# A change to a kernel

A Trainium2 kernel in raw Bass. Each change is traced through the code before it is run; then its result is given, and at the end why.

## The inputs

From the reference program:

~~~python
kernel_name = 'mk_cond_seq_d2_seqx_r4_2eda0f'
~~~

The reference program's inputs, by name, type and shape:

~~~text
x: float32 [128, 64, 256]
itok_B_0_2: int32 [128]
itok_B_0_15: int32 [128]
L0_cond_w1_nr: float32 [256, 256]
L0_cond_b1_nr: float32 [256]
L0_cond_w2_nr: float32 [256, 256]
L0_cond_b2_nr: float32 [256]
L0_cond_w1_tsr: float32 [256, 256]
L0_cond_b1_tsr: float32 [256]
L0_cond_w2_tsr: float32 [256, 256]
L0_cond_b2_tsr: float32 [256]
L0_cond_w1_sr: float32 [256, 512]
L0_cond_b1_sr: float32 [512]
L0_cond_w2_sr: float32 [512, 256]
L0_cond_b2_sr: float32 [256]
L0_cond_w3_sr: float32 [256, 256]
L0_cond_b3_sr: float32 [256]
L0_cond_gamma: float32 [256]
L0_cond_beta: float32 [256]
L1_cond_down_W: float32 [64, 256]
L1_cond_down_b: float32 [64]
L1_cond_up_W: float32 [256, 64]
L1_cond_up_b: float32 [256]
L1_cond_expert_W: float32 [16, 64, 64]
L1_cond_expert_b: float32 [16, 64]
L1_cond_domain_emb: float32 [16, 64]
L1_cond_ln_gamma: float32 [256]
L1_cond_ln_beta: float32 [256]
~~~

## The kernel

This version passes the check below. Parts that the changes do not touch are left out, as marked.

~~~python
from contextlib import ExitStack
import concourse.bass as bass
from concourse import mybir
F32 = mybir.dt.float32
F32R = mybir.dt.float32r
I32 = mybir.dt.int32
ALU = mybir.AluOpType
ACT = mybir.ActivationFunctionType
AX = mybir.AxisListType
P = 128
EPS = 1e-5
# ... lines 12 to 23 stand in the diff
    TT = N // P
    S_MIN = B // G
    S_MAX = S_MIN + KINDS - 1
    POS = (S_MAX + 1) * G
    WIDTH = POS + 6 * G
    assert B == P and 2 * T == P and 2 * A == P and TT == 2 and KC == 2
    assert out.shape[0] == B + KINDS * (G - 1)
    with ExitStack() as ctx:
        def sb(name, shape, dt=F32):
            return ctx.enter_context(nc.sbuf_tensor(name, shape, dt))
        def ps(name, shape):
# ... lines 35 to 71 stand in the diff
        ones2 = sb("ones2", [2, P], F32R)
        seq_no = sb("seq_no", [P, 1])
        pos_no = sb("pos_no", [P, POS])
        sc = sb("sort_scratch", [P, 40])
        kind1 = sb("kind_onehot", [P, KINDS])
        start = sb("kind_start", [P, KINDS + 1])
        nslot_i = sb("kind_slots_i", [P, KINDS], I32)
        nslot_s = sb("kind_slots_s", [P, KINDS], I32)
        table_at = sb("table_at", [P, 1])
        kind_no = sb("kind_no", [P, 1])
        place = sb("place", [P, POS])
        below = sb("below", [P, POS])
        pad = sb("pad_scratch", [1, 4, POS])
        IDS = sb("ids", [1, 4, WIDTH], I32)
        BND = sb("bounds", [1, KINDS], I32)
        BE = sb("expert_const", [A + 1, TE])
        CH = sb("const_hi", [TE, H], F32R)
        CL = sb("const_lo", [TE, H], F32R)
        T1 = sb("table_hi", [P, TE * H], F32R)
        T2 = sb("table_lo", [A + 2, TE * H], F32R)
        mhalf = sb("minus_half", [P, TT])
        XF = [sb(f"x{p}", [P, G, T, KC]) for p in range(2)]
        XH = [sb(f"x_hi{p}", [P, G, T, KC], F32R) for p in range(2)]
        XL = [sb(f"x_lo{p}", [P, G, T, KC], F32R) for p in range(2)]
        h1 = sb("h1", [P, 2 * KC, N])
        h1h = sb("h1_hi", [P, 2 * KC, N], F32R)
        h1l = sb("h1_lo", [P, 2 * KC, N], F32R)
        h2 = sb("h2", [P, KC, N])
        h2h = sb("h2_hi", [P, KC, N], F32R)
        h2l = sb("h2_lo", [P, KC, N], F32R)
        ZN = sb("zn", [P, TT, H])
        YT = [sb(f"yt{p}", [P, KC, N]) for p in range(2)]
        GF = [sb(f"gelu_f{p}", [P, N]) for p in range(2)]
        S = [sb(f"stack{p}", [P, TT, 3, T], F32R) for p in range(2)]
        X2 = [sb(f"stack_hi{p}", [A + 2, TT, 3, T], F32R) for p in range(2)]
        N2 = [sb(f"n{p}", [P, TT, H]) for p in range(2)]
        O = [sb(f"o{p}", [P, TT, H]) for p in range(2)]
        ST = [[sb(f"st{n}{p}", [P, TT, 6]) for p in range(2)] for n in range(2)]
        MV = [[sb(f"mv{n}{p}", [P, TT, 2]) for p in range(2)] for n in range(2)]
        VE = [[sb(f"ve{n}{p}", [P, TT]) for p in range(2)] for n in range(2)]
        RS = [[sb(f"rs{n}{p}", [P, TT]) for p in range(2)] for n in range(2)]
        NM = [[sb(f"nm{n}{p}", [P, TT]) for p in range(2)] for n in range(2)]
        H0 = ps("ps_h0", [P, 2, N])
        H1 = ps("ps_h1", [P, 2, N])
        ZP = [ps(f"ps_z{p}", [P, TT, H]) for p in range(2)]
        TP = ps("ps_t", [P, KC, N])
# ... lines 118 to 130 stand in the diff
        s_zero_last = sem("s_zero_last")
        s_placed = sem("s_placed")
        s_weights = sem("s_weights")
        s_rank = sem("s_rank")
# ... lines 135 to 137 left out
        s_const_ps = sem("s_const_ps")
        s_ct = sem("s_ct")
        s_ct_in = sem("s_ct_in")
        s_lb = sem("s_lb")
        s_lb_low = sem("s_lb_low")
        s_fold = sem("s_fold")
        s_fold_hi = sem("s_fold_hi")
        s_fold_lo = sem("s_fold_lo")
        s_stack = sem("s_stack")
# ... lines 147 to 175 left out
        s_made = sem("s_made")
        u_ps = sem("u_ps")
        n2_act = sem("n2_act")
        o_mul = sem("o_mul")
# ... lines 180 to 194 stand in the diff
                    yield g - lag
            elif where == MAIN or g >= lag:
                yield g - lag
        def bounds(eng):
            eng.wait_ge(s_load_ids, 1)
            _, v = nc.values_load_multi_w_load_instructions(
                BND[0:1, 0:KINDS], engines=[eng.engine], min_val=0, max_val=S_MAX,
                skip_runtime_bounds_check_because="sums of counts that add up to the number of sequences")
            return v
        def four(eng, row, slot, top):
            _, v = nc.values_load_multi_w_load_instructions(
                IDS[0:1, row, bass.ds(slot * G, G)], engines=[eng.engine], min_val=0, max_val=top,
                skip_runtime_bounds_check_because="the entries are worked out from one-hot sums")
            return v
        def kind_of(eng, slot):
            _, v = nc.values_load_multi_w_load_instructions(
                IDS[0:1, 3, bass.ds(slot * G, 1)], engines=[eng.engine], min_val=0, max_val=OTHER,
                skip_runtime_bounds_check_because="the entries are worked out from one-hot sums")
            return v[0]
        def pair_cols(tile):
            return tile[:, :, 0:3:2, :]
        def flat(ap):
            return ap.rearrange("p a n -> p (a n)")
# ... lines 218 to 228 stand in the diff
                for k in range(G):
                    src = x_feat[bass.ds(ids[k], 1), :, :, :].rearrange("a p t c -> (a p) t c")
                    sp.dma_start(XF[p][:, k, :, :], src).then_inc(ld_x[p], 16)
            n_slots = bounds(sp)[OTHER]
# ... lines 233 to 240 stand in the diff
                for slot in on_slot(sp, g, 4, where, n_slots):
                    sp.wait_ge(st_out[p], 16 * G * (i - 1))
                    sp.sem_inc(out_free, 1)
                for slot in on_slot(sp, g, 3, where, n_slots):
                    q = 1 - p
                    ids = four(sp, 1, slot, out.shape[0] - 1)
                    sp.wait_ge(o_made, slot + 1)
                    for k in range(G):
                        sp.dma_start(out[bass.ds(ids[k], 1), :, :].rearrange("a t n -> (a t) n"),
                                     O[q][T * (k % 2):T * (k % 2) + T, k // 2, :]).then_inc(st_out[q], 16)
        @block.gpsimd
        def _(pool):
            pool.memset(ones[:, :], 1.0)
            pool.memset(ident[:, :], 0.0).then_inc(s_const, 1)
            pool.iota(seq_no[:, :], pattern=[[0, 1]], base=0, channel_multiplier=1,
                      allow_small_or_imprecise_dtypes=True)
            pool.iota(pos_no[:, :], pattern=[[1, POS]], base=0, channel_multiplier=0,
                      allow_small_or_imprecise_dtypes=True).then_inc(s_const, 1)
            pool.wait_ge(s_const, 2)
            pool.affine_select(out=before[:, :], in_=ones[:, :], compare_op=ALU.is_gt, fill=0.0, base=0,
                               pattern=[[1, P]], channel_multiplier=-1)
# ... lines 262 to 283 stand in the diff
                        power(1, slot, q)
                with pool.If(g < b_sr):
                    for slot in on_slot(pool, g, 0, where, n_slots):
                        low(h1l[:, 0:2, :], h1[:, 0:2, :], h1h[:, 0:2, :], h0_full, h0_lo, g)
                        low(h1l[:, 2:4, :], h1[:, 2:4, :], h1h[:, 2:4, :], h1_full, h1_lo, g)
                        last_power()
                        low(h2l[:, :, :], h2[:, :, :], h2h[:, :, :], h2_full, h2_lo, g)
                        power(0, slot, p)
                with pool.Else():
                    for slot in on_slot(pool, g, 0, where, n_slots):
                        low(h2l[:, 0, :], h2[:, 0, :], h2h[:, 0, :], h0_full, h0_lo, g)
                        low(h2l[:, 1, :], h2[:, 1, :], h2h[:, 1, :], h1_full, h1_lo, g)
                    last_power()
                    for slot in on_slot(pool, g, 0, where, n_slots):
                        power(0, slot, p)
        @block.vector
        def _(dve):
            done = [0]
            def step(ins):
                done[0] += 1
# ... lines 304 to 316 stand in the diff
            step(dve.tensor_reduce(sc[:, 4:5], kind1[:, 0:OTHER], AX.X, ALU.add))
            dve.tensor_scalar(kind1[:, OTHER:KINDS], sc[:, 4:5], -1.0, 1.0, ALU.mult, ALU.add).then_inc(s_kinds, 1)
            dve.tensor_scalar(LO, D, 0.0, None, ALU.is_lt)
            dve.tensor_scalar(HI, D, float(E), None, ALU.is_ge)
            step(dve.tensor_scalar(sc[:, 5:6], D, 0.0, float(E), ALU.max, ALU.min))
            step(dve.scalar_tensor_tensor(out=sc[:, 6:7], in0=LO, scalar=float(E), in1=sc[:, 5:6],
                                          op0=ALU.mult, op1=ALU.add))
            step(dve.tensor_tensor(sc[:, 7:8], sc[:, 6:7], HI, ALU.add))
            dve.scalar_tensor_tensor(out=sc[:, 30:31], in0=kind1[:, TSR:TSR + 1], scalar=2.0,
                                     in1=kind1[:, NR:NR + 1], op0=ALU.mult, op1=ALU.add)
            step(dve.tensor_scalar(table_at[:, :], sc[:, 7:8], float(H), None, ALU.mult))
            step(dve.scalar_tensor_tensor(out=kind_no[:, :], in0=kind1[:, OTHER:KINDS], scalar=float(OTHER),
                                          in1=sc[:, 30:31], op0=ALU.mult, op1=ALU.add))
            dve.wait_ge(s_rank, 2)
            step(dve.tensor_scalar(nslot_i[:, :], H1[:, 0, 0:KINDS], float(G - 1), None, ALU.add))
            step(dve.tensor_scalar(nslot_s[:, :], nslot_i[:, :], G.bit_length() - 1, None, ALU.arith_shift_right))
            step(dve.tensor_copy(sc[:, 8:8 + KINDS], nslot_s[:, :]))
            for k in range(KINDS):
                step(dve.tensor_tensor(start[:, k + 1:k + 2], start[:, k:k + 1], sc[:, 8 + k:9 + k], ALU.add))
            dve.tensor_copy(BND[:, :], start[0:1, 1:KINDS + 1])
            step(dve.scalar_tensor_tensor(out=sc[:, 16:16 + KINDS], in0=start[:, 0:KINDS], scalar=float(G),
                                          in1=H0[:, 0, 0:KINDS], op0=ALU.mult, op1=ALU.add))
            step(dve.tensor_tensor(sc[:, 20:20 + KINDS], sc[:, 16:16 + KINDS], kind1[:, :], ALU.mult))
            step(dve.tensor_reduce(sc[:, 24:25], sc[:, 20:20 + KINDS], AX.X, ALU.add))
            dve.wait_ge(s_const, 3)
            dve.tensor_scalar(place[:, :], pos_no[:, :], sc[:, 24:25], None, ALU.is_equal).then_inc(s_placed, 1)
# ... lines 343 to 372 stand in the diff
                dve.tensor_copy(XH[p][:, :, :, :], XF[p][:, :, :, :]).then_inc(x_hi, 1)
            def input_low(slot, p):
                dve.wait_ge(x_hi, slot + 1)
                dve.tensor_tensor(XL[p][:, :, :, :], XF[p][:, :, :, :], XH[p][:, :, :, :].bitcast(F32),
# ... lines 377 to 390 stand in the diff
                dve.tensor_tensor(T2[0:A, at], flat(bank[0:A, :, :]), T1[0:A, at].bitcast(F32),
                                  ALU.subtract).then_inc(s_fold_lo, 1)
            def statistics(n, bank, slot, p):
                for t in range(TT):
                    dve.bn_stats(ST[n][p][:, t, :], bank[:, t, :]).then_inc(stat[n], 1)
                dve.wait_ge(stat[n], 2 * TT * slot + TT)
                dve.sem_inc(stats_seen, 1)
                for t in range(TT):
                    dve.bn_aggr(MV[n][p][:, t, :], ST[n][p][:, t, :]).then_inc(stat[n], 1)
                dve.wait_ge(stat[n], 2 * TT * slot + 2 * TT)
                dve.tensor_scalar(VE[n][p][:, :], MV[n][p][:, :, 1], EPS, None, ALU.add).then_inc(var[n], 1)
            def minus_mean(n, slot, p):
                dve.wait_ge(rstd[n], slot + 1)
                dve.scalar_tensor_tensor(out=NM[n][p][:, :], in0=MV[n][p][:, :, 0], scalar=-1.0, in1=RS[n][p][:, :],
# ... lines 405 to 411 stand in the diff
                    lo = pair_cols(S[p])[A:P]
                    dve.tensor_tensor(lo, GF[p][A:P, :].rearrange("p (a b t) -> p a b t", a=TT, b=2),
                                      lo.bitcast(F32), ALU.subtract)
                    dve.tensor_copy(pair_cols(X2[p])[0:A], pair_cols(S[p])[0:A].bitcast(F32)).then_inc(s_made, 1)
                for slot in on_slot(dve, g, 3, where, n_slots):
                    minus_mean(1, slot, q)
                for slot in on_slot(dve, g, 0, where, n_slots):
                    dve.wait_ge(z_ps, slot + 1)
                    statistics(0, ZP[p], slot, p)
                for slot in on_slot(dve, g, 3, where, n_slots):
# ... lines 422 to 424 left out
                for slot in on_slot(dve, g, 0, where, n_slots):
                    minus_mean(0, slot, p)
                for slot in on_slot(dve, g, 3, where, n_slots):
                    dve.wait_ge(o_mul, slot + 1)
                    dve.tensor_tensor(O[q][:, :, :], O[q][:, :, :], both(1), ALU.add).then_inc(o_made, 1)
                for slot in on_slot(dve, g, 2, where, n_slots):
                    dve.wait_ge(u_ps, slot + 1)
                    statistics(1, UP[p], slot, p)
                if where == HEAD and g == -1:
                    input_high(1, 0, 1)
                    input_low(1, 1)
                else:
                    for slot in on_slot(dve, g, -2, where, n_slots):
# ... lines 438 to 470 stand in the diff
                for dst, ready in ((high, high_ready), (full, full_ready)):
                    for m in range(n):
                        ins = act.activation(dst[:, m, :], src[m], ACT.Gelu, bias=COL[:, bass.ds(col + m, 1)])
                    ins.then_inc(ready, 1)
            def normalise(n, dst, bank, slot, p, ready):
                act.wait_ge(nmr[n], slot + 1)
                for t in range(TT):
# ... lines 478 to 484 stand in the diff
                        act.wait_ge(h2_ps, g + 1)
                        gelu(h2[:, :, :], h2h[:, :, :], [ZP[p][:, 0, :], ZP[p][:, 1, :]], COL_B2_SR, h2_hi, h2_full)
                for slot in on_slot(act, g, 3, where, n_slots):
                    normalise(1, N2[q], UP[q], slot, q, n2_act)
                for slot in on_slot(act, g, 1, where, n_slots):
                    act.wait_ge(t_ps, slot + 1)
                    for c in range(KC):
                        ins = act.activation(YT[q][:, c, :], TP[:, c, :], ACT.Identity,
                                             bias=COL[:, COL_BETA1 + c:COL_BETA1 + c + 1],
                                             scale=COL[:, COL_G1 + c:COL_G1 + c + 1])
                    ins.then_inc(yt_act, 1)
                with act.If(g + 1 < b_sr):
# ... lines 497 to 500 left out
                with act.Else():
                    for slot in on_slot(act, g, -1, where, n_slots):
# ... lines 503 to 507 left out
                for slot in on_slot(act, g, 1, where, n_slots):
                    act.wait_ge(d_ps, slot + 1)
                    src = DP[:, 0:N].rearrange("p (a b t) -> p a b t", a=TT, b=2)
                    act.activation(pair_cols(S[q]), src, ACT.Gelu, bias=COL[:, COL_DOWN_B:COL_DOWN_B + 1])
                    act.activation(GF[q][A:P, :], DP[A:P, 0:N], ACT.Gelu,
# ... lines 513 to 518 stand in the diff
            pe.wait_ge(s_kinds, 1)
            pe.matmul(H0[:, 0, 0:KINDS], before[:, :], kind1[:, :], start=True, stop=True).then_inc(s_rank, 1)
            pe.matmul(H1[:, 0, 0:KINDS], ones[:, :], kind1[:, :], start=True, stop=True).then_inc(s_rank, 1)
            pe.wait_ge(s_placed, 2)
# ... lines 523 to 556 stand in the diff
            def residual(bank, source):
                for t in range(TT):
                    for c in range(KC):
                        ins = pe.matmul(bank[:, t, c * P:(c + 1) * P], source(t, c), ident[:, :],
                                        start=(t == 0 and c == 0), stop=False,
                                        is_transpose=True)
                return ins
# ... lines 564 to 566 left out
            def input_tile(p):
                return lambda t, c: flat(XF[p][:, 2 * t:2 * t + 2, :, c])
            def last_layer(kind, highs, lows, p):
                residual(ZP[p], lambda t, c: flat(XF[p][:, 2 * t:2 * t + 2, :, c])).then_inc(x_used, 1)
# ... lines 571 to 587 stand in the diff
                if where == HEAD and slot == 0:
                    pe.wait_ge(s_ct, 1)
                pe.wait_ge(zn_act, slot + 1)
                for c in range(KC):
                    for t in range(TT):
                        ins = pe.transpose(TP[:, c, t * P:(t + 1) * P], ZN[:, t, c * P:(c + 1) * P], ident[:, :])
                ins.then_inc(t_ps, 1)
            def expert(slot, p, where):
                at = four(pe, 2, slot, (TE - 1) * H)
                if where == HEAD and slot == 0:
                    pe.wait_ge(s_ct_in, 32)
                    pe.wait_ge(s_fold_lo, TE // 2)
                    pe.wait_ge(s_stack, 2)
                if where != HEAD or slot >= 2:
                    pe.wait_ge(n2_act, slot - 1)
                residual(UP[p], lambda t, c: YT[p][:, c, t * P:(t + 1) * P])
                pe.wait_ge(s_made, slot + 1)
                for t in range(TT):
                    for d in range(2):
                        for stack, table in ((S[p], T1), (X2[p], T2)):
                            ins = pe.matmul(UP[p][:, t, :], flat(stack[:, t, :, :])[:, d * T:d * T + P],
                                            table[:, bass.ds(at[2 * t + d], H)], start=False,
                                            stop=(table is T2 and t == TT - 1 and d == 1))
                ins.then_inc(u_ps, 1)
            def adapter(g, p, where):
                for slot in on_slot(pe, g, 1, where, n_slots):
# ... lines 614 to 625 stand in the diff
                    pe.wait_ge(zn_act, g - 1)
                for half, (high, low) in enumerate(((h0_hi, h0_lo), (h1_hi, h1_lo))):
                    chunks = (2 * half, 2 * half + 1)
# ... lines 629 to 650 stand in the diff
                        pe.wait_ge(h0_hi, g + 1)
                        pe.wait_ge(h1_hi, g + 1)
                    def lows():
                        pe.wait_ge(h0_lo, g + 1)
                        pe.wait_ge(h1_lo, g + 1)
                    last_layer(kind, highs, lows, p)
                adapter(g, p, where)
# ... lines 658 to 668 stand in the diff
                    pe.wait_ge(s_zero_last, 1)
                if where == HEAD and g == 1:
                    for name in W:
# ... lines 672 to 685 stand in the diff
                        by_next_kind(g, q, where, lambda: finish_other(g, p, where))
# ... lines 687 to 695 stand in the diff
    from concourse.bass_utils import run_bass_kernel_spmd as run
    v = {k: np.ascontiguousarray(a) for k, a in inputs.items()}
    x = v["x"]
# ... lines 699 to 724 stand in the diff
    for name, a in data.items():
        a = np.ascontiguousarray(a)
        arrays[f"in_{name}"] = a
        args.append(nc.dram_tensor(f"in_{name}", a.shape, mybir.dt.from_np(a.dtype), kind="ExternalInput").ap())
    args.append(nc.dram_tensor("out_0", (B + PADDING, T, H), F32, kind="ExternalOutput").ap())
    conditioned_layers(nc, *args)
    r = run(nc, [arrays], core_ids=[0])
    return r.results[0]["out_0"][:B]
~~~

## The check

Each version is built for the chip and then run in the instruction-level simulator with its race detector on. The run must end, and the outputs must be finite and agree with the reference within bounds. A version can fail by a data race, a semaphore race, a deadlock, NaN or inf, wrong values, a read of memory that it has not written, or a refusal by the build. The simulator fills memory that was never written with NaN and refuses most reads of bytes that still belong to an earlier tile.

## Change 1, to the kernel above

~~~diff
--- before.py
+++ after.py
@@ -12,12 +12,11 @@
 SR, NR, TSR, OTHER = range(4)
 KINDS = 4
 COL_B2_SR, COL_B1_NR, COL_B1_TSR, COL_B1_SR, COL_G1, COL_BETA1, COL_DOWN_B, COLS = 0, 2, 4, 6, 10, 12, 14, 15
-def conditioned_layers(nc, x_feat, cond, dom, w1_nr, w2_nr, w1_tsr, w2_tsr, w1_sr, w2_sr, w3_sr,
-                       cols, last_b, gain2, down_t, up_b1, expert_t, expert_b_t, emb_t, out):
+def conditioned_layers(nc, x_feat, cond_dom, w1_sr, w2_sr, w1_two, last_w, last_b, per_feature, per_unit, out):
     B, _, T, KC = x_feat.shape
     H = KC * P
-    A = down_t.shape[-1]
-    E = expert_t.shape[1]
+    A = per_unit.shape[0] - 1
+    E = (per_unit.shape[1] - H) // (2 + 2 * A)
     TE = E + 2
     G = 4
     N = G * T
@@ -35,37 +34,25 @@
             return ctx.enter_context(nc.psum_tensor(name, shape, F32))
         def sem(name):
             return ctx.enter_context(nc.semaphore(name))
-        W_DRAM = {"w1_sr": w1_sr, "w2_sr": w2_sr, "w3_sr": w3_sr, "w1_nr": w1_nr, "w2_nr": w2_nr,
-                  "w1_tsr": w1_tsr, "w2_tsr": w2_tsr}
-        LAST = {"w3_sr": SR, "w2_nr": NR, "w2_tsr": TSR}
-        W, WH, WL = {}, {}, {}
-        for name, w in W_DRAM.items():
-            if name in LAST:
-                continue
-            shape = [P, w.shape[0] // P, w.shape[1]]
-            W[name] = sb(name + "_sb", shape)[:, :, :]
-            WH[name] = sb(name + "_hi", shape, F32R)[:, :, :]
-            WL[name] = sb(name + "_lo", shape, F32R)[:, :, :]
-        last_f = sb("last_sb", [P, KINDS, KC, H])
-        last_hi = sb("last_hi", [P, KINDS * KC * H], F32R)
-        last_lo = sb("last_lo", [P, KINDS * KC * H], F32R)
-        for name, kind in LAST.items():
-            at = slice(kind * KC * H, (kind + 1) * KC * H)
-            W[name] = last_f[:, kind, :, :]
-            WH[name] = last_hi[:, at].rearrange("p (c n) -> p c n", c=KC)
-            WL[name] = last_lo[:, at].rearrange("p (c n) -> p c n", c=KC)
-        COL = sb("col_sb", [P, COLS])
+        W_DRAM = {"w1_sr": w1_sr, "w2_sr": w2_sr, "last": last_w, "w1_two": w1_two}
+        W_COLS = {name: w.shape[1] for name, w in W_DRAM.items()}
+        LW = KC * H
+        W = {n: sb(n + "_sb", [P, c]) for n, c in W_COLS.items()}
+        WH = {n: sb(n + "_hi", [P, c + LW * (n == "last")], F32R) for n, c in W_COLS.items()}
+        WL = {n: sb(n + "_lo", [P, c + LW * (n == "last")], F32R) for n, c in W_COLS.items()}
+        FEAT = sb("per_feature_sb", [P, COLS + KC * 2 * A + 2 * H])
+        COL = FEAT[:, 0:COLS]
+        DD = FEAT[:, COLS:COLS + KC * 2 * A].rearrange("p (c m) -> p c m", c=KC)
+        G2 = FEAT[:, COLS + KC * 2 * A:].rearrange("p (v n) -> p v n", v=2)
+        UNIT = sb("per_unit_sb", [A + 1, H + 2 * E + TE * 2 * A])
+        UPB = UNIT[:, 0:H]
+        EB = UNIT[0:A, H:H + E]
+        EM = UNIT[0:A, H + E:H + 2 * E]
+        EXP = UNIT[0:A, H + 2 * E:].rearrange("p (e m) -> p e m", e=TE)
         LB = sb("last_b_sb", [1, KINDS, TT, H])
         LBH = sb("last_b_hi", [2, KINDS * TT * H], F32R)
         LBL = sb("last_b_lo", [1, KINDS * TT * H], F32R)
-        G2 = sb("gain2_sb", [P, 2, H])
-        DD = sb("down_dup", [P, KC, 2, A])
-        UPB = sb("up_b_sb", [A + 1, H])
-        EXP = sb("expert_sb", [A, TE, 2, A])
-        EB = sb("expert_b_sb", [A, E])
-        EM = sb("emb_sb", [A, E])
-        CONDI = sb("cond_i", [P, 1], I32)
-        DOMI = sb("dom_i", [P, 1], I32)
+        IDI = sb("ids_i", [P, 2], I32)
         ident = sb("ident", [P, P])
         before = sb("before", [P, P])
         ones = sb("ones", [P, P])
@@ -118,13 +105,12 @@
         DP = ps("ps_d", [P, 2 * N])
         UP = [ps(f"ps_u{p}", [P, TT, H]) for p in range(2)]
         s_ids_in = sem("s_ids_in")
-        s_col_in = sem("s_col_in")
+        s_feat_in = sem("s_feat_in")
         s_lb_in = sem("s_lb_in")
-        s_g2_in = sem("s_g2_in")
         s_w_in = {n: sem("in_" + n) for n in W}
         s_wh = {n: sem("hi_" + n) for n in W}
         s_wl = {n: sem("lo_" + n) for n in W}
-        s_e_in = sem("s_e_in")
+        s_unit_in = sem("s_unit_in")
         s_const = sem("s_const")
         s_prep = sem("s_prep")
         s_kinds = sem("s_kinds")
@@ -180,15 +166,22 @@
         o_made = sem("o_made")
         HEAD, MAIN, TAIL = "head", "main", "tail"
         HEAD_STEPS = 4
+        PAIRS = 3
+        assert 3 * PAIRS * 2 == TE
         TAIL_START = S_MIN - S_MIN % 2 - 2
         LAST_STEP = S_MAX + 4
-        def steps(eng):
+        def steps(eng, n_slots, last_lag):
             for g in range(-1, HEAD_STEPS):
                 yield g, g // 2, g % 2, HEAD
-            for first, last, where in ((HEAD_STEPS, TAIL_START, MAIN), (TAIL_START, LAST_STEP + 1, TAIL)):
-                with eng.Fori(first // 2, last // 2) as i:
-                    for p in range(2):
-                        yield 2 * i + p, i, p, where
+            with eng.Fori(HEAD_STEPS // 2, TAIL_START // 2) as i:
+                for p in range(2):
+                    yield 2 * i + p, i, p, MAIN
+            with eng.Fori(TAIL_START // 2, (LAST_STEP + 1) // 2) as i:
+                for p in range(2):
+                    with eng.If(2 * i + p < n_slots + last_lag):
+                        yield 2 * i + p, i, p, TAIL
+        def pairs(where, g):
+            return range(PAIRS * (g + 1), PAIRS * (g + 2)) if where == HEAD and g < 2 else ()
         def on_slot(eng, g, lag, where, n_slots):
             if where == TAIL:
                 with eng.If(g < n_slots + lag):
@@ -218,11 +211,9 @@
         block = ctx.enter_context(nc.Block())
         @block.sync
         def _(sp):
-            sp.dma_start(CONDI[:, :], cond).then_inc(s_ids_in, 16)
-            sp.dma_start(DOMI[:, :], dom).then_inc(s_ids_in, 16)
+            sp.dma_start(IDI[:, :], cond_dom).then_inc(s_ids_in, 16)
             for name in W:
-                sp.dma_start(W[name],
-                             W_DRAM[name].rearrange("(c p) n -> p c n", p=P)).then_inc(s_w_in[name], 16)
+                sp.dma_start(W[name][:, :], W_DRAM[name]).then_inc(s_w_in[name], 16)
             def load(slot, p, tile_free):
                 ids = four(sp, 0, slot, B - 1)
                 tile_free()
@@ -233,8 +224,13 @@
             for p in range(2):
                 load(p, p, lambda: None)
             sp.sem_inc(out_free, 2)
+            sp.wait_ge(s_lb, 1)
+            sp.dma_start(LBH[1:2, :].bitcast(F32), LBL[:, :].bitcast(F32)).then_inc(s_lb_low, 16)
+            sp.wait_ge(s_ct, 1)
+            sp.dma_start(T2[A:A + 1, :].bitcast(F32), CH[:, :].bitcast(F32)).then_inc(s_ct_in, 16)
+            sp.dma_start(T2[A + 1:A + 2, :].bitcast(F32), CL[:, :].bitcast(F32)).then_inc(s_ct_in, 16)
             sp.wait_ge(s_ids, 1)
-            for g, i, p, where in steps(sp):
+            for g, i, p, where in steps(sp, n_slots, 4):
                 if not (where == HEAD and g < 0):
                     for slot in on_slot(sp, g, -2, where, n_slots):
                         load(slot, p, lambda: sp.wait_ge(x_used, g + 1))
@@ -262,22 +258,19 @@
             pool.affine_select(out=ident[:, :], in_=ident[:, :], compare_op=ALU.not_equal, fill=1.0, base=0,
                                pattern=[[-1, P]], channel_multiplier=1)
             pool.memset(mhalf[:, :], -0.5).then_inc(s_const, 1)
-            def low_half(name):
+            for name in W:
+                cut = slice(0, W_COLS[name])
                 pool.wait_ge(s_wh[name], 1)
-                pool.tensor_tensor(WL[name], W[name], WH[name].bitcast(F32),
+                pool.tensor_tensor(WL[name][:, cut], W[name][:, :], WH[name][:, cut].bitcast(F32),
                                    ALU.subtract).then_inc(s_wl[name], 1)
-            low_half("w1_sr")
-            n_slots_all = bounds(pool)
-            b_sr, n_slots = n_slots_all[SR], n_slots_all[OTHER]
-            for name in ("w2_sr", "w3_sr", "w1_nr", "w2_nr", "w1_tsr", "w2_tsr"):
-                low_half(name)
+            b_sr, _, _, n_slots = bounds(pool)
             def low(dst, full, high, made, ready, g):
                 pool.wait_ge(made, g + 1)
                 pool.tensor_tensor(dst, full, high.bitcast(F32), ALU.subtract).then_inc(ready, 1)
             def power(n, slot, p):
                 pool.wait_ge(var[n], slot + 1)
                 pool.tensor_tensor(RS[n][p][:, :], VE[n][p][:, :], mhalf[:, :], ALU.pow).then_inc(rstd[n], 1)
-            for g, i, p, where in steps(pool):
+            for g, i, p, where in steps(pool, n_slots, 3):
                 q = 1 - p
                 def last_power():
                     for slot in on_slot(pool, g, 3, where, n_slots):
@@ -304,13 +297,19 @@
                 ins.then_inc(s_prep, 1)
                 dve.wait_ge(s_prep, done[0])
             C, D, LO, HI = sc[:, 0:1], sc[:, 1:2], sc[:, 2:3], sc[:, 3:4]
-            for half in (last_hi, last_lo):
-                ins = dve.memset(half[:, OTHER * KC * H:].bitcast(F32), 0.0)
+            for half in (WH["last"], WL["last"]):
+                ins = dve.memset(half[:, OTHER * LW:].bitcast(F32), 0.0)
             ins.then_inc(s_zero_last, 1)
+            for p in range(2):
+                dve.memset(S[p][:, :, :, :].bitcast(F32), 0.0)
+                step(dve.memset(X2[p][:, :, :, :].bitcast(F32), 0.0))
+                dve.memset(X2[p][A:A + 2, :, 0:3:2, :].bitcast(F32), 1.0).then_inc(s_stack, 1)
+            dve.memset(BE[A:A + 1, :], 1.0)
+            dve.memset(ones2[:, :].bitcast(F32), 1.0)
+            dve.memset(LB[:, OTHER, :, :], 0.0)
             dve.memset(start[:, 0:1], 0.0)
-            dve.wait_ge(s_ids_in, 32)
-            step(dve.tensor_copy(C, CONDI[:, :]))
-            dve.tensor_copy(D, DOMI[:, :])
+            dve.wait_ge(s_ids_in, 16)
+            step(dve.tensor_copy(sc[:, 0:2], IDI[:, :]))
             dve.tensor_scalar(kind1[:, SR:SR + 1], C, 2.0, None, ALU.is_equal)
             dve.tensor_scalar(kind1[:, NR:NR + 1], C, 0.0, None, ALU.is_equal)
             step(dve.tensor_scalar(kind1[:, TSR:TSR + 1], C, 1.0, None, ALU.is_equal))
@@ -343,30 +342,22 @@
             dve.tensor_scalar(below[:, :], pos_no[:, :], sc[:, 24:25], None, ALU.is_gt).then_inc(s_placed, 1)
             dve.wait_ge(s_ids_ps, 1)
             dve.tensor_copy(IDS[:, 0, 0:POS], ZP[0][0:1, 0, 0:POS]).then_inc(s_load_ids, 1)
+            dve.wait_ge(s_unit_in, 16)
+            dve.tensor_tensor(BE[0:A, 0:E], EB, EM, ALU.add)
+            dve.tensor_copy(BE[0:A, E:E + 1], EM[:, 0:1])
+            dve.tensor_copy(BE[0:A, E + 1:E + 2], EM[:, E - 1:E])
+            for e in (E, E + 1):
+                for d in range(2):
+                    last = dve.tensor_copy(EXP[:, e, d * A:(d + 1) * A], ident[0:A, 0:A])
+            last.then_inc(s_weights, 1)
             dve.wait_ge(s_ids_ps, 2)
             step(dve.tensor_scalar(pad[:, 0, :], H1[0:1, 1, 0:POS], -1.0, float(B), ALU.mult, ALU.add))
             step(dve.tensor_tensor(pad[:, 1, :], pad[:, 0, :], pos_no[0:1, :], ALU.add))
             step(dve.tensor_tensor(pad[:, 2, :], DP[0:1, 0:POS], pad[:, 1, :], ALU.mult))
             step(dve.tensor_tensor(pad[:, 3, :], pad[:, 1, :], pad[:, 2, :], ALU.subtract))
             step(dve.tensor_tensor(IDS[:, 1, 0:POS], ZP[0][0:1, 0, 0:POS], pad[:, 3, :], ALU.add))
-            dve.tensor_copy(IDS[:, 3, 0:POS], TP[0:1, 1, 0:POS])
+            dve.tensor_copy(IDS[:, 3, 0:POS], ZP[1][0:1, 0, 0:POS])
             dve.tensor_copy(IDS[:, 2, 0:POS], H0[0:1, 1, 0:POS]).then_inc(s_ids, 1)
-            dve.wait_ge(s_e_in, 80)
-            dve.tensor_tensor(BE[0:A, 0:E], EB[:, :], EM[:, :], ALU.add)
-            dve.tensor_copy(BE[0:A, E:E + 1], EM[:, 0:1])
-            dve.tensor_copy(BE[0:A, E + 1:E + 2], EM[:, E - 1:E])
-            dve.memset(BE[A:A + 1, :], 1.0)
-            for e in (E, E + 1):
-                for d in range(2):
-                    last = dve.tensor_copy(EXP[:, e, d, :], ident[0:A, 0:A])
-            last.then_inc(s_weights, 1)
-            dve.wait_ge(s_lb_in, 32)
-            dve.memset(ones2[:, :].bitcast(F32), 1.0)
-            lb = LB[:, :, :, :].rearrange("p k t n -> p (k t n)")
-            step(dve.memset(LB[:, OTHER, :, :], 0.0))
-            step(dve.tensor_copy(LBH[0:1, :], lb))
-            dve.tensor_tensor(LBL[:, :], lb, LBH[0:1, :].bitcast(F32),
-                              ALU.subtract).then_inc(s_lb, 1)
             n_slots = bounds(dve)[OTHER]
             def input_high(slot, i, p):
                 dve.wait_ge(ld_x[p], 16 * G * (i + 1))
@@ -377,14 +368,14 @@
                                   ALU.subtract).then_inc(x_lo, 1)
             input_high(0, 0, 0)
             input_low(0, 0)
+            dve.wait_ge(s_lb_in, 16)
+            lb = LB[:, :, :, :].rearrange("p k t n -> p (k t n)")
+            step(dve.tensor_copy(LBH[0:1, :], lb))
+            dve.tensor_tensor(LBL[:, :], lb, LBH[0:1, :].bitcast(F32), ALU.subtract).then_inc(s_lb, 1)
             dve.wait_ge(s_const_ps, 1)
             step(dve.tensor_copy(CH[:, :], TP[0:TE, 0, :]))
             dve.tensor_tensor(CL[:, :], TP[0:TE, 0, :], CH[:, :].bitcast(F32), ALU.subtract).then_inc(s_ct, 1)
-            for p in range(2):
-                step(dve.memset(S[p][:, :, :, :].bitcast(F32), 0.0))
-                step(dve.memset(X2[p][:, :, :, :].bitcast(F32), 0.0))
-                dve.memset(X2[p][A:A + 2, :, 0:3:2, :].bitcast(F32), 1.0).then_inc(s_stack, 1)
-            for j in range(TE // 2):
+            def table_low(j):
                 bank = UP[j % 2]
                 at = slice(2 * H * j, 2 * H * (j + 1))
                 dve.wait_ge(s_fold_hi, j + 1)
@@ -405,7 +396,7 @@
                                          op0=ALU.mult, op1=ALU.mult).then_inc(nmr[n], 1)
             def both(row):
                 return G2[:, row, :].unsqueeze(1).to_broadcast([P, TT, H])
-            for g, i, p, where in steps(dve):
+            for g, i, p, where in steps(dve, n_slots, 3):
                 q = 1 - p
                 for slot in on_slot(dve, g, 2, where, n_slots):
                     dve.wait_ge(g_act, slot + 1)
@@ -438,33 +429,21 @@
                         input_high(slot, i + 1, p)
                     for slot in on_slot(dve, g, -2, where, n_slots):
                         input_low(slot, p)
+                for j in pairs(where, g):
+                    table_low(j)
         @block.scalar
         def _(act):
-            for d in range(2):
-                act.dma_start(EXP[:, 0:E, d, :], expert_t).then_inc(s_e_in, 16)
-            for dst, src in ((UPB[:, :], up_b1), (EB[:, :], expert_b_t), (EM[:, :], emb_t)):
-                act.dma_start(dst, src).then_inc(s_e_in, 16)
-            act.dma_start(COL[:, :], cols).then_inc(s_col_in, 16)
-            for t in range(TT):
-                act.dma_start(LB[:, 0:OTHER, t, :], last_b).then_inc(s_lb_in, 16)
-            for d in range(2):
-                act.dma_start(DD[:, :, d, :], down_t).then_inc(s_col_in, 16)
-            act.dma_start(G2[:, :, :], gain2.partition_broadcast(P)).then_inc(s_g2_in, 16)
-            def high_half(name):
+            act.dma_start(UNIT[:, 0:per_unit.shape[1]], per_unit).then_inc(s_unit_in, 16)
+            act.dma_start(FEAT[:, :], per_feature).then_inc(s_feat_in, 16)
+            act.dma_start(LB[:, 0:OTHER, :, :], last_b).then_inc(s_lb_in, 16)
+            for name in W:
                 act.wait_ge(s_w_in[name], 16)
-                act.copy(WH[name], W[name]).then_inc(s_wh[name], 1)
-            for name in W:
-                high_half(name)
-            for j in range(TE // 2):
+                act.copy(WH[name][:, 0:W_COLS[name]], W[name][:, :]).then_inc(s_wh[name], 1)
+            def table_high(j):
                 bank = UP[j % 2]
                 act.wait_ge(s_fold, j + 1)
                 act.copy(T1[:, 2 * H * j:2 * H * (j + 1)], flat(bank[:, :, :])).then_inc(s_fold_hi, 1)
-            act.wait_ge(s_lb, 1)
-            act.dma_start(LBH[1:2, :].bitcast(F32), LBL[:, :].bitcast(F32)).then_inc(s_lb_low, 16)
-            act.wait_ge(s_ct, 1)
-            act.dma_start(T2[A:A + 1, :].bitcast(F32), CH[:, :].bitcast(F32)).then_inc(s_ct_in, 16)
-            act.dma_start(T2[A + 1:A + 2, :].bitcast(F32), CL[:, :].bitcast(F32)).then_inc(s_ct_in, 16)
-            act.wait_ge(s_col_in, 48)
+            act.wait_ge(s_feat_in, 16)
             b_sr, b_nr, b_tsr, n_slots = bounds(act)
             def gelu(full, high, src, col, high_ready, full_ready):
                 n = len(src)
@@ -478,7 +457,7 @@
                     ins = act.activation(dst[:, t, :], bank[:, t, :], ACT.Identity, bias=NM[n][p][:, t:t + 1],
                                          scale=RS[n][p][:, t:t + 1])
                 ins.then_inc(ready, 1)
-            for g, i, p, where in steps(act):
+            for g, i, p, where in steps(act, n_slots, 3):
                 q = 1 - p
                 for slot in on_slot(act, g, 0, where, n_slots):
                     with act.If(g < b_sr):
@@ -513,6 +492,8 @@
                                    bias=COL[A:P, COL_DOWN_B:COL_DOWN_B + 1]).then_inc(g_act, 1)
                 for slot in on_slot(act, g, 0, where, n_slots):
                     normalise(0, ZN, ZP[p], slot, p, zn_act)
+                for j in pairs(where, g):
+                    table_high(j)
         @block.tensor
         def _(pe):
             pe.wait_ge(s_const, 3)
@@ -523,34 +504,35 @@
             pe.matmul(ZP[0][0:1, 0, 0:POS], seq_no[:, :], place[:, :], start=True, stop=True).then_inc(s_ids_ps, 1)
             pe.matmul(DP[0:1, 0:POS], ones[:, 0:1], place[:, :], start=True, stop=True)
             pe.matmul(H0[0:1, 1, 0:POS], table_at[:, :], place[:, :], start=True, stop=True)
-            pe.matmul(TP[0:1, 1, 0:POS], kind_no[:, :], place[:, :], start=True, stop=True)
+            pe.matmul(ZP[1][0:1, 0, 0:POS], kind_no[:, :], place[:, :], start=True, stop=True)
             pe.matmul(H1[0:1, 1, 0:POS], ones[:, 0:1], below[:, :], start=True, stop=True).then_inc(s_ids_ps, 1)
             pe.wait_ge(s_weights, 1)
-            pe.matmul(TP[0:TE, 0, :], BE[:, :], UPB[:, :], start=True, stop=True).then_inc(s_const_ps, 1)
-            for j in range(TE // 2):
-                bank = UP[j % 2]
-                if j >= 2:
-                    pe.wait_ge(s_fold_lo, j - 1)
-                for e in range(2):
-                    ins = pe.matmul(bank[:, e, :], flat(EXP[:, 2 * j + e, :, :]), UPB[0:A, :], start=True, stop=True)
-                ins.then_inc(s_fold, 1)
+            pe.matmul(TP[0:TE, 0, :], BE[:, :], UPB, start=True, stop=True).then_inc(s_const_ps, 1)
             pe.wait_ge(s_ids, 1)
             b_sr, b_nr, b_tsr, n_slots = bounds(pe)
             def products(out_ap, lhs, rhs, first, last):
                 for n, (a, b) in enumerate(((0, 0), (0, 1), (1, 0))):
                     ins = pe.matmul(out_ap, lhs[a], rhs[b], start=first and n == 0, stop=last and n == 2)
                 return ins
-            def weight(name, c, cut):
-                return WH[name][:, c, cut], WL[name][:, c, cut]
+            def table_pair(j):
+                bank = UP[j % 2]
+                if j >= 2:
+                    pe.wait_ge(s_fold_lo, j - 1)
+                for e in range(2):
+                    ins = pe.matmul(bank[:, e, :], EXP[:, 2 * j + e, :], UPB[0:A, :], start=True, stop=True)
+                ins.then_inc(s_fold, 1)
+            def weight(name, row, width, c, m):
+                at = slice((row + c) * width + m * P, (row + c) * width + (m + 1) * P)
+                return WH[name][:, at], WL[name][:, at]
             def weights_ready(where, slot, *names):
                 if where == HEAD and slot < 2:
                     for name in names:
                         pe.wait_ge(s_wl[name], 1)
-            def first_layer(name, g, p, per_bank):
+            def first_layer(name, row, g, p, per_bank):
                 for m in range(2 * per_bank):
                     bank, ready = ((H0, h0_ps), (H1, h1_ps))[m // per_bank]
                     for c in range(KC):
-                        ins = products(bank[:, m % per_bank, :], weight(name, c, slice(m * P, (m + 1) * P)),
+                        ins = products(bank[:, m % per_bank, :], weight(name, row, 2 * per_bank * P, c, m),
                                        (flat(XH[p][:, :, :, c]), flat(XL[p][:, :, :, c])), c == 0, c == KC - 1)
                     if m % per_bank == per_bank - 1:
                         ins.then_inc(ready, 1)
@@ -571,17 +553,17 @@
                 pe.matmul(flat(ZP[p][:, :, :]), ones2[:, :], LBH[:, bass.ds(kind * (TT * H), TT * H)],
                           start=False, stop=False)
                 def rows(half, c):
-                    return half[:, bass.ds(kind * (KC * H) + c * H, H)]
+                    return half[:, bass.ds(kind * LW + c * H, H)]
                 highs()
                 for t in range(TT):
                     for c in range(KC):
-                        for half in (last_hi, last_lo):
+                        for half in (WH["last"], WL["last"]):
                             pe.matmul(ZP[p][:, t, :], h2h[:, c, t * P:(t + 1) * P], rows(half, c),
                                       start=False, stop=False)
                 lows()
                 for t in range(TT):
                     for c in range(KC):
-                        ins = pe.matmul(ZP[p][:, t, :], h2l[:, c, t * P:(t + 1) * P], rows(last_hi, c),
+                        ins = pe.matmul(ZP[p][:, t, :], h2l[:, c, t * P:(t + 1) * P], rows(WH["last"], c),
                                         start=False, stop=(t == TT - 1 and c == KC - 1))
                 ins.then_inc(z_ps, 1)
             def transposes(slot, where):
@@ -614,12 +596,12 @@
                     transposes(slot, where)
                 for slot in on_slot(pe, g, 2, where, n_slots):
                     expert(slot, p, where)
-            def start_layer_0(name, g, q, per_bank, where):
+            def start_layer_0(name, row, g, q, per_bank, where):
                 for slot in on_slot(pe, g, -1, where, n_slots):
                     weights_ready(where, g + 1, name)
                     pe.wait_ge(x_hi, g + 2)
                     pe.wait_ge(x_lo, g + 2)
-                    first_layer(name, g, q, per_bank)
+                    first_layer(name, row, g, q, per_bank)
             def finish_sr(g, p, where):
                 weights_ready(where, g, "w2_sr")
                 if where != HEAD or g >= 2:
@@ -629,22 +611,22 @@
                     pe.wait_ge(high, g + 1)
                     for m in range(KC):
                         for c in chunks:
-                            for n, w in enumerate(weight("w2_sr", c, slice(m * P, (m + 1) * P))):
+                            for n, w in enumerate(weight("w2_sr", 0, H, c, m)):
                                 pe.matmul(ZP[p][:, m, :], w, h1h[:, c, :], start=(m == c == n == 0), stop=False)
                     pe.wait_ge(low, g + 1)
                     for m in range(KC):
                         for c in chunks:
-                            ins = pe.matmul(ZP[p][:, m, :], WH["w2_sr"][:, c, m * P:(m + 1) * P], h1l[:, c, :],
+                            ins = pe.matmul(ZP[p][:, m, :], weight("w2_sr", 0, H, c, m)[0], h1l[:, c, :],
                                             start=False, stop=(m == KC - 1 and c == 2 * KC - 1))
                 ins.then_inc(h2_ps, 1)
                 adapter(g, p, where)
-                weights_ready(where, g, "w3_sr")
+                weights_ready(where, g, "last")
                 pe.wait_ge(h2_full, g + 1)
                 last_layer(SR, lambda: None, lambda: pe.wait_ge(h2_lo, g + 1), p)
             def finish_other(g, p, where):
                 for slot in on_slot(pe, g, 0, where, n_slots):
                     kind = kind_of(pe, slot)
-                    weights_ready(where, g, "w2_nr", "w2_tsr")
+                    weights_ready(where, g, "last")
                     if where != HEAD or g >= 2:
                         pe.wait_ge(zn_act, g - 1)
                     def highs():
@@ -658,11 +640,11 @@
             def by_next_kind(g, q, where, before):
                 with pe.If(g + 1 < b_nr):
                     before()
-                    start_layer_0("w1_nr", g, q, 1, where)
+                    start_layer_0("w1_two", 0, g, q, 1, where)
                 with pe.Else():
                     before()
-                    start_layer_0("w1_tsr", g, q, 1, where)
-            for g, i, p, where in steps(pe):
+                    start_layer_0("w1_two", KC, g, q, 1, where)
+            for g, i, p, where in steps(pe, n_slots, 2):
                 q = 1 - p
                 if where == HEAD and g == 0:
                     pe.wait_ge(s_lb_low, 16)
@@ -672,14 +654,14 @@
                         pe.wait_ge(s_wl[name], 1)
                 if where == HEAD and g < 0:
                     with pe.If(b_sr > 0):
-                        start_layer_0("w1_sr", g, q, 2, where)
+                        start_layer_0("w1_sr", 0, g, q, 2, where)
                     with pe.Else():
                         by_next_kind(g, q, where, lambda: None)
                 else:
                     with pe.If(g < b_sr):
                         finish_sr(g, p, where)
                         with pe.If(g + 1 < b_sr):
-                            start_layer_0("w1_sr", g, q, 2, where)
+                            start_layer_0("w1_sr", 0, g, q, 2, where)
                         with pe.Else():
                             by_next_kind(g, q, where, lambda: None)
                     with pe.Else():
@@ -687,9 +669,11 @@
                 for slot in on_slot(pe, g, 1, where, n_slots):
                     pe.wait_ge(yt_act, slot + 1)
                     for c in range(KC):
-                        ins = pe.matmul(DP[:, 0:N], flat(DD[:, c, :, :]), YT[q][:, c, :],
+                        ins = pe.matmul(DP[:, 0:N], DD[:, c, :], YT[q][:, c, :],
                                         start=(c == 0), stop=(c == KC - 1))
                     ins.then_inc(d_ps, 1)
+                for j in pairs(where, g):
+                    table_pair(j)
 def kernel(**inputs):
     import numpy as np
     import concourse.bacc as bacc
@@ -699,26 +683,37 @@
     B, T, H = x.shape
     KC = H // P
     PADDING = 3 * KINDS
-    def halves(name):
+    def vector(name):
         return v[name].reshape(-1, P).T
-    down_b = v["L1_cond_down_b"]
+    def weights(*names):
+        return np.concatenate([v[n].reshape(-1, P, v[n].shape[1]).transpose(1, 0, 2).reshape(P, -1) for n in names],
+                              axis=1)
+    def every_row(a, rows=P):
+        return np.broadcast_to(a.reshape(1, -1), (rows, a.size))
+    up = v["L1_cond_up_W"].T
+    A, E = v["L1_cond_down_W"].shape[0], v["L1_cond_expert_W"].shape[0]
+    down = v["L1_cond_down_W"].T.reshape(KC, P, A).transpose(1, 0, 2)
+    down_b = v["L1_cond_down_b"].reshape(A, 1)
+    expert = v["L1_cond_expert_W"].transpose(1, 0, 2)
+    last_b = np.stack([v["L0_cond_b3_sr"], v["L0_cond_b2_nr"], v["L0_cond_b2_tsr"]])
+    per_unit = np.zeros((A + 1, H + 2 * E + 2 * A * E), np.float32)
+    per_unit[A, 0:H] = v["L1_cond_up_b"]
+    per_unit[0:A] = np.concatenate([up, v["L1_cond_expert_b"].T, v["L1_cond_domain_emb"].T,
+                                    np.concatenate([expert, expert], axis=2).reshape(A, -1)], axis=1)
     data = {
         "x_feat": x.reshape(B, T, KC, P).transpose(0, 3, 1, 2),
-        "cond": v["itok_B_0_2"].reshape(B, 1),
-        "dom": v["itok_B_0_15"].reshape(B, 1),
-        "w1_nr": v["L0_cond_w1_nr"], "w2_nr": v["L0_cond_w2_nr"],
-        "w1_tsr": v["L0_cond_w1_tsr"], "w2_tsr": v["L0_cond_w2_tsr"],
-        "w1_sr": v["L0_cond_w1_sr"], "w2_sr": v["L0_cond_w2_sr"], "w3_sr": v["L0_cond_w3_sr"],
-        "cols": np.concatenate([halves("L0_cond_b2_sr"), halves("L0_cond_b1_nr"), halves("L0_cond_b1_tsr"),
-                                halves("L0_cond_b1_sr"), halves("L0_cond_gamma"), halves("L0_cond_beta"),
-                                np.concatenate([down_b, down_b]).reshape(P, 1)], axis=1),
-        "last_b": np.stack([v["L0_cond_b3_sr"], v["L0_cond_b2_nr"], v["L0_cond_b2_tsr"]])[None],
-        "gain2": np.stack([v["L1_cond_ln_gamma"], v["L1_cond_ln_beta"]]),
-        "down_t": v["L1_cond_down_W"].T.reshape(KC, P, -1).transpose(1, 0, 2),
-        "up_b1": np.concatenate([v["L1_cond_up_W"].T, v["L1_cond_up_b"][None]], axis=0),
-        "expert_t": v["L1_cond_expert_W"].transpose(1, 0, 2),
-        "expert_b_t": v["L1_cond_expert_b"].T,
-        "emb_t": v["L1_cond_domain_emb"].T,
+        "cond_dom": np.stack([v["itok_B_0_2"], v["itok_B_0_15"]], axis=1),
+        "w1_sr": weights("L0_cond_w1_sr"),
+        "w2_sr": weights("L0_cond_w2_sr"),
+        "w1_two": weights("L0_cond_w1_nr", "L0_cond_w1_tsr"),
+        "last_w": weights("L0_cond_w3_sr", "L0_cond_w2_nr", "L0_cond_w2_tsr"),
+        "last_b": np.stack([last_b, last_b], axis=1)[None],
+        "per_feature": np.concatenate([
+            vector("L0_cond_b2_sr"), vector("L0_cond_b1_nr"), vector("L0_cond_b1_tsr"), vector("L0_cond_b1_sr"),
+            vector("L0_cond_gamma"), vector("L0_cond_beta"), np.concatenate([down_b, down_b], axis=0),
+            np.concatenate([down, down], axis=2).reshape(P, -1),
+            every_row(v["L1_cond_ln_gamma"]), every_row(v["L1_cond_ln_beta"])], axis=1),
+        "per_unit": per_unit,
     }
     nc = bacc.Bacc("TRN2", target_bir_lowering=False, num_devices=1)
     arrays, args = {}, []
~~~

### Trace

1. The hunks in order.
- Signature: packed inputs. `A` and `E` are derived from `per_unit`.
- SBUF: `W/WH/WL` become 2D, with `"last"` holding three kinds, plus a zero tail in `WH` and `WL`. `FEAT` holds COL, DD and G2, and `UNIT` holds UPB, EB, EM and EXP. `IDI` replaces two id tiles.
- Semaphores: `s_feat_in` and `s_unit_in` replace `s_col_in`, `s_g2_in` and `s_e_in`.
- `steps` gets a tail `If`, and `pairs` is new.
- SP: one id DMA, 2D weight DMAs, and the LBH and T2 row DMAs taken over from ACT.
- Pool: all low halves come before `bounds`.
- DVE: memsets go early, the BE/EXP work goes before `s_ids`, kind numbers come from `ZP[1]`, and `table_low` is in the loop.
- ACT: three packed DMAs, and `table_high` in the loop.
- PE: the kind matmul goes to `ZP[1]`, weights use a flat index, and `table_pair` is in the loop.
- Host: packing.

2. Does the packing agree with the views? `per_unit` has H+2E+2AE columns, so `(cols - H)//(2+2A)` gives E exactly. The new assert needs TE=18, so E=16, which fits a domain input named 0 to 15. `UNIT` is 256+32+18·128 = 2592 words. The DMA fills 256+32+2048 = 2336, and DVE fills experts 16 and 17. Row A beyond H is never read, since EB, EM and EXP stop at row A. The host concatenates `[expert, expert]` on axis 2, so column e·128+d·64+a matches `d * A:(d + 1) * A`. UPB row A is the bias.

3. `FEAT`: 2+2+2+4+2+2+1 = 15 = COLS, then DD as [P,2,128], then 2·256 gains. Total 783 words, the same bytes as COL+DD+G2 before. `UNIT` also equals its former parts (10368 bytes), so the space of these two stays level.

4. Weight indices. `w1_sr` has width 2·2·128 = 512, two chunks, and `(row + c) * width + m * P` reaches at most 1·512+3·128. `w2_sr` has width 256 and c up to 3, ending at 1024. `w1_two` uses rows 0 and KC=2 with width 256; TSR is the second matrix. `last` packs w3_sr, w2_nr, w2_tsr as SR, NR, TSR with LW=512. The zero tail 1536:2048 is written by the DVE memset and guarded by `s_zero_last` at g=0. The copies stop at `W_COLS`, so nothing overlaps that tail. The dictionary order of `data` equals the signature's.

5. Who writes row 0 of LB, BE and ones2 before their reads? `LB[:, OTHER]`, `BE[A:A+1]` and `ones2` are memset before `step(dve.tensor_copy(sc[:, 0:2], ...))`, whose `s_prep` wait follows them on in-order DVE. The LB copy then waits `s_lb_in` 16, one DMA, one count. X2's zero fill is stepped before the 1.0 fill over the same bytes. ACT's later writes to S come after `bounds(act)`, which waits `s_load_ids`, incremented by DVE after those memsets. `s_ids_in` is now 16 for one DMA.

6. Could PSUM collide in the prologue? PE writes ZP[0], DP, H0, ZP[1], H1, then waits `s_weights` and writes TP. DVE meanwhile reads ZP[0] for IDS row 0 after `s_ids_ps` 1; PE is then on other banks. After `s_ids_ps` 2 DVE reads H1, DP, ZP[0], ZP[1] and H0, while PE may write only TP. The kind row left TP for ZP[1], so that pair is in different banks. PE returns to the read banks only after `pe.wait_ge(s_ids, 1)`. H0 and H1 second matmuls clear bits, not data, and their first halves were read before `s_placed`. DVE reads TP for CH and CL after `s_const_ps`; the first transpose into TP waits `s_ct` 1.

7. Does the early `s_weights` block make a circle? DVE waits `s_unit_in` (an ACT DMA with no predecessor wait), then increments `s_weights`. PE needs only that. `ident` is covered by `dve.wait_ge(s_const, 3)`. No circle.

8. Fold trips. `pairs` gives g=-1: 0,1,2; g=0: 3,4,5; g=1: 6,7,8; nine pairs, 18 tables. At g=-1 PE does layer 0 of slot 0, then pair 0 in UP[0], pair 1 in UP[1], and pair 2 waits `s_fold_lo` 1. ACT at g=-1 does the slot 0 gelus, which PE has already fed, then `table_high(0)` on `s_fold` 1. DVE at g=-1 does input 1, then `table_low(0)` on `s_fold_hi` 1. That gives `s_fold_lo` 1, and PE goes on.

9. At g=0, PE's pair 3 waits 2 and pair 4 waits 3, both from g=-1 work. Pair 5 waits 4, from DVE's `table_low(3)`, behind `z_ps`, `rstd` and input 2. Input 2 needs `x_used` 1, which PE gave in `last_layer`. ACT's `table_high(3)` stands behind the slot 1 gelus and `normalise`, whose sources PE, Pool and DVE deliver before. At g=1, ACT needs `t_ps` and `d_ps`, both issued by PE ahead of pairs 6 to 8. At g=2 `expert` waits `s_fold_lo` 9 before the first residual into UP[0]; DVE's reads of both UP banks are over by then. The order closes.

10. SP now waits `s_lb` and `s_ct` before its loop. Both follow only `input_low(0, 0)`, the LB DMA and `s_const_ps`; loads 0 and 1 are already issued. PE at g=0 waits `s_lb_low` 16. `s_ct_in` reaches 32 from two DMAs and is awaited as 32. No waiter is ahead of its own source.

11. Tail guard. TAIL_START=30, the last trip is g=39. PE uses lags up to 2, Pool, DVE and ACT up to 3, SP up to 4; these equal the `last_lag` arguments. With n_slots=32, PE skips g=34 on, where every lag 2 body was empty. With 35, PE runs to g=36. The omitted trips contained no increments.

12. Removed waits. DD is read by PE after `yt_act`, which ACT increments after `s_feat_in` 16. G2 is read by DVE in the visible add after `o_mul`; the multiply is in left-out lines 422 to 424, so its wait is unseen. The visible N2 chain passes through ACT, after the FEAT wait. No printed line still names `s_g2_in`; whether a left-out one does cannot be read here, and nothing printed shows it.

13. Pool calls all four low halves before `bounds`. Each needs only the SP DMA and the ACT copy, so it is a delay. PE waits `s_wl` for the first two slots and for all names at g=1.

14. Weighing: no printed line yields a race, circle or wrong index. The riskiest new access is the UP fold inside the head steps, closed by `pe.wait_ge(s_fold_lo, TE // 2)` and the j-1 wait. The leftover risk is the unseen user of `s_g2_in`. The forecast is a pass.

Verdict before the run: it passes the check (chance of passing: 84 in 100).

### Result

The version passed the check.

## Why change 1 passed

A near version failed with a data race:

~~~text
PsumBankConflict: PSUM bank conflict (core 0): DVE READ(ps_t) and the earlier PE WRITE(ps_t) both use PSUM bank 4, partitions 0-31, and nothing orders them: the earlier instruction is PE instruction #8 and engine DVE is only synchronized with PE instructions through #7.
Prior Instruction I-2246 :  PE Matmult wait:S[s_weights]>=1 out=[dt.float32@ps_t_set:[[512, 18], [1, 256]]] in=[dt.float32@per_unit_sb_set:[[2592, 65], [1, 256]], dt.float32@expert_const_set:[[18, 65], [1, 18]]] start_tensor_calc=True stop_tensor_calc=True tile_size=(128, 32) tile_position=(0, 0)  update:S[s_const_ps]++1
[cut]
~~~

From that version to this one:

~~~diff
--- before.py
+++ after.py
@@ -357,5 +357,5 @@
             step(dve.tensor_tensor(pad[:, 3, :], pad[:, 1, :], pad[:, 2, :], ALU.subtract))
             step(dve.tensor_tensor(IDS[:, 1, 0:POS], ZP[0][0:1, 0, 0:POS], pad[:, 3, :], ALU.add))
-            dve.tensor_copy(IDS[:, 3, 0:POS], TP[0:1, 1, 0:POS])
+            dve.tensor_copy(IDS[:, 3, 0:POS], ZP[1][0:1, 0, 0:POS])
             dve.tensor_copy(IDS[:, 2, 0:POS], H0[0:1, 1, 0:POS]).then_inc(s_ids, 1)
             n_slots = bounds(dve)[OTHER]
@@ -505,5 +505,5 @@
             pe.matmul(DP[0:1, 0:POS], ones[:, 0:1], place[:, :], start=True, stop=True)
             pe.matmul(H0[0:1, 1, 0:POS], table_at[:, :], place[:, :], start=True, stop=True)
-            pe.matmul(TP[0:1, 1, 0:POS], kind_no[:, :], place[:, :], start=True, stop=True)
+            pe.matmul(ZP[1][0:1, 0, 0:POS], kind_no[:, :], place[:, :], start=True, stop=True)
             pe.matmul(H1[0:1, 1, 0:POS], ones[:, 0:1], below[:, :], start=True, stop=True).then_inc(s_ids_ps, 1)
             pe.wait_ge(s_weights, 1)
~~~

The fragile place is the moved `s_weights` block. DVE now does `last.then_inc(s_weights, 1)` before it waits for `s_ids_ps` 2 and copies the slot tables. After `pe.wait_ge(s_weights, 1)` PE may write `TP[0:TE, 0, :]` at once, with nothing ordering it after those copies.

The near version still had the kind row in `TP[0:1, 1, 0:POS]`. It differs from this one only in that matmul and the copy that reads it. Its message names that write, the matmul with `wait:S[s_weights]>=1`, and a DVE READ of `ps_t`: bank 4, partitions 0-31, DVE synchronized with PE only through #7 while the write is #8. The second instruction is cut, so the copy into `IDS[:, 3, 0:POS]` is the likely reader. The columns differ, but the PSUM page's rule goes by bank and 32-partition quadrant.

Here both lines use `ZP[1][0:1, 0, 0:POS]`. PE writes that bank again only past `pe.wait_ge(s_ids, 1)`, and DVE increments `s_ids` on a copy behind the kind copy. In the kernel before the change the kind row in TP was safe because `last.then_inc(s_weights, 1)` stood after the IDS copies on DVE's in-order queue.

On a chip. No chip run of this version is shown, and a pass in the simulator leaves that open.

The trace in hindsight. The forecast was right. Step 6 decided it: it lists what PE may write while DVE reads, finds "PE may write only TP", and sees that the kind row has left that bank. It does not say that the earlier `s_weights` increment is what makes the move necessary. The fold counts (nine pairs, `s_fold_lo` 9), the 2592 words of UNIT and the 783 of FEAT recount correctly. Step 12 left open whether an unseen line still names `s_g2_in`; the pass settles that, since a missing name would have stopped the build. Steps 8 and 9 rest partly on left-out ACT lines for the gelus, and the pass agrees with them.

To carry over. When a semaphore increment is moved ahead of an engine's PSUM reads, list every bank the released engine may then read or write, and check that none of the pending reads uses the same bank and 32-partition quadrant, even at other columns.
